# Reordering the routing tail of the audio tower kernel: slot tables, block owners, expert-bias adds and the start of the expert loop

A Trainium2 kernel in raw Bass, reviewed for correctness before it was run.

## The reference

~~~python
import numpy as np
import jax
import jax.numpy as jnp
def _softmax(x, axis=-1):
    return jax.nn.softmax(x, axis=axis)
def _gelu(x):
    return jax.nn.gelu(x, approximate=True)
def _silu(x):
    return jax.nn.silu(x)
def _sigmoid(x):
    return jax.nn.sigmoid(x)
def _layernorm(x, axis=-1, eps=1e-05):
    m = jnp.mean(x, axis=axis, keepdims=True)
    v = jnp.var(x, axis=axis, keepdims=True)
    return (x - m) / jnp.sqrt(v + eps)
def _scatter_add(tgt, idx, src, axis=0):
    return tgt.at[idx].add(src)
def _segment_sum(src, seg, n):
    return jax.ops.segment_sum(src, seg, n)
kernel_name = 'mk_audio_tower_d1_tok_audfeat768_r4_5dee88'
def setup_inputs(seed: int=0):
    np.random.seed(seed)
    _w = jnp.asarray
    def _rec_inputs():
        import jax
        import jax.numpy as jnp
        _rk = jax.random.key(seed)
        x = -0.000253961 + 1 * jax.random.normal(jax.random.fold_in(_rk, 1), (64, 90, 250), jnp.float32)
        return x
    x = _rec_inputs()
    def _L0_tok_setup():
        import jax, jax.numpy as jnp
        import numpy as np
        CHANNELS = 90
        PATCH = 16
        EMBED = 192
        key = jax.random.key(seed)
        k_x, k_w, k_b = jax.random.split(key, 3)
        in_feat = CHANNELS * PATCH
        x = jax.random.normal(k_x, (128, CHANNELS, 512), dtype=jnp.float32)
        bound = 1.0 / np.sqrt(in_feat)
        W = jax.random.uniform(k_w, (EMBED, in_feat), dtype=jnp.float32, minval=-bound, maxval=bound)
        b = jax.random.uniform(k_b, (EMBED,), dtype=jnp.float32, minval=-bound, maxval=bound)
        return {'x': x, 'W': W, 'b': b}
    _L0_tok_all = _L0_tok_setup()
    _L0_tok_in = {k: v for k, v in _L0_tok_all.items() if k in ('W', 'b')}
    del _L0_tok_all
    def _L0_attn_setup():
        import math
        import jax, jax.numpy as jnp
        import numpy as np
        B, N, D_IN, D_OUT = (8, 512, 192, 192)
        key = jax.random.key(seed)
        k1, k2, k3 = jax.random.split(key, 3)
        x = jax.random.normal(k1, (B, N, D_IN), dtype=jnp.float32)
        W_qkv = jax.random.normal(k2, (D_IN, 3 * D_OUT), dtype=jnp.float32) * (1.0 / math.sqrt(D_IN))
        b_qkv = jax.random.normal(k3, (3 * D_OUT,), dtype=jnp.float32) * 0.02
        return {'x': x, 'W_qkv': W_qkv, 'b_qkv': b_qkv}
    _L0_attn_all = _L0_attn_setup()
    _L0_attn_in = {k: v for k, v in _L0_attn_all.items() if k in ('W_qkv', 'b_qkv')}
    del _L0_attn_all
    def _L0_ffn_setup():
        import jax, jax.numpy as jnp
        import numpy as np
        E = 16
        K = 4
        H = 192
        I = 384
        LIMIT = 7.0
        ALPHA = 1.702
        EPS = 1e-05
        def rmsnorm(x, scale):
            xf = x.astype(jnp.float32)
            inv = jax.lax.rsqrt(jnp.mean(xf * xf, axis=-1, keepdims=True) + EPS)
            return (xf * inv).astype(x.dtype) * scale
        def swiglu(x, limit=LIMIT, alpha=ALPHA):
            x_glu = x[..., ::2]
            x_lin = x[..., 1::2]
            x_glu = jnp.minimum(x_glu, limit)
            x_lin = jnp.clip(x_lin, -limit, limit)
            return x_glu * jax.nn.sigmoid(alpha * x_glu) * (x_lin + 1.0)
        key = jax.random.key(seed)
        ks = jax.random.split(key, 7)
        s = 0.02
        return {'x': jax.random.normal(ks[0], (2, 256, H), dtype=jnp.float32), 'norm_scale': jnp.ones((H,), dtype=jnp.float32), 'gate_w': jax.random.normal(ks[1], (E, H), dtype=jnp.float32) * s, 'gate_b': jnp.zeros((E,), dtype=jnp.float32), 'mlp1_w': jax.random.normal(ks[2], (E, 2 * I, H), dtype=jnp.float32) * s, 'mlp1_b': jax.random.normal(ks[3], (E, 2 * I), dtype=jnp.float32) * s, 'mlp2_w': jax.random.normal(ks[4], (E, H, I), dtype=jnp.float32) * s, 'mlp2_b': jax.random.normal(ks[5], (E, H), dtype=jnp.float32) * s}
    _L0_ffn_all = _L0_ffn_setup()
    _L0_ffn_in = {k: v for k, v in _L0_ffn_all.items() if k in ('norm_scale', 'gate_w', 'gate_b', 'mlp1_w', 'mlp1_b', 'mlp2_w', 'mlp2_b')}
    del _L0_ffn_all
    return {'x': x, 'L0_tok_W': _L0_tok_in['W'], 'L0_tok_b': _L0_tok_in['b'], 'L0_attn_W_qkv': _L0_attn_in['W_qkv'], 'L0_attn_b_qkv': _L0_attn_in['b_qkv'], 'L0_ffn_norm_scale': _L0_ffn_in['norm_scale'], 'L0_ffn_gate_w': _L0_ffn_in['gate_w'], 'L0_ffn_gate_b': _L0_ffn_in['gate_b'], 'L0_ffn_mlp1_w': _L0_ffn_in['mlp1_w'], 'L0_ffn_mlp1_b': _L0_ffn_in['mlp1_b'], 'L0_ffn_mlp2_w': _L0_ffn_in['mlp2_w'], 'L0_ffn_mlp2_b': _L0_ffn_in['mlp2_b']}
def reference(x, L0_tok_W, L0_tok_b, L0_attn_W_qkv, L0_attn_b_qkv, L0_ffn_norm_scale, L0_ffn_gate_w, L0_ffn_gate_b, L0_ffn_mlp1_w, L0_ffn_mlp1_b, L0_ffn_mlp2_w, L0_ffn_mlp2_b):
    import jax
    import jax.numpy as jnp
    def _L0_tok_ref(x, W, b):
        import jax, jax.numpy as jnp
        import numpy as np
        CHANNELS = 90
        PATCH = 16
        EMBED = 192
        B, C, T = x.shape
        n = T // PATCH
        patches = x[:, :, :n * PATCH].reshape(B, C, n, PATCH)
        patches = patches.transpose(0, 2, 1, 3).reshape(B, n, C * PATCH)
        return jnp.einsum('bnf,ef->bne', patches, W) + b
    def _L0_attn_ref(x, W_qkv, b_qkv):
        import math
        import jax, jax.numpy as jnp
        import numpy as np
        B, N, D_IN, D_OUT = (8, 512, 192, 192)
        d_out = D_OUT
        qkv = jnp.einsum('bnd,de->bne', x, W_qkv) + b_qkv
        q = qkv[:, :, :d_out]
        k = qkv[:, :, d_out:2 * d_out]
        v = qkv[:, :, 2 * d_out:3 * d_out]
        scale = 1.0 / math.sqrt(d_out)
        scores = jnp.einsum('bqd,bkd->bqk', q, k) * scale
        attn = jax.nn.softmax(scores, axis=-1)
        context = jnp.einsum('bqk,bkd->bqd', attn, v)
        return context
    def _L0_ffn_ref(x, norm_scale, gate_w, gate_b, mlp1_w, mlp1_b, mlp2_w, mlp2_b):
        import jax, jax.numpy as jnp
        import numpy as np
        E = 16
        K = 4
        H = 192
        I = 384
        LIMIT = 7.0
        ALPHA = 1.702
        EPS = 1e-05
        def rmsnorm(x, scale):
            xf = x.astype(jnp.float32)
            inv = jax.lax.rsqrt(jnp.mean(xf * xf, axis=-1, keepdims=True) + EPS)
            return (xf * inv).astype(x.dtype) * scale
        def swiglu(x, limit=LIMIT, alpha=ALPHA):
            x_glu = x[..., ::2]
            x_lin = x[..., 1::2]
            x_glu = jnp.minimum(x_glu, limit)
            x_lin = jnp.clip(x_lin, -limit, limit)
            return x_glu * jax.nn.sigmoid(alpha * x_glu) * (x_lin + 1.0)
        B, T, _ = x.shape
        t = rmsnorm(x, norm_scale)
        g = jnp.einsum('bth,eh->bte', t, gate_w) + gate_b
        top_vals, top_idx = jax.lax.top_k(g, K)
        route_w = jax.nn.softmax(top_vals, axis=-1)
        t_flat = t.reshape(B * T, H)
        idx_flat = top_idx.reshape(B * T, K)
        w_flat = route_w.reshape(B * T, K)
        onehot = jax.nn.one_hot(idx_flat, E, dtype=t_flat.dtype)
        comb = jnp.einsum('nke,nk->ne', onehot, w_flat)
        h = jnp.einsum('nh,ech->nec', t_flat, mlp1_w) + mlp1_b
        a = swiglu(h)
        y = jnp.einsum('nec,ehc->neh', a, mlp2_w) + mlp2_b
        out_flat = jnp.einsum('neh,ne->nh', y, comb)
        return x + out_flat.reshape(B, T, H)
    h = _L0_tok_ref(x, L0_tok_W, L0_tok_b)
    h = h + _L0_attn_ref(_layernorm(h, axis=-1), L0_attn_W_qkv, L0_attn_b_qkv)
    h = h + _L0_ffn_ref(_layernorm(h, axis=-1), L0_ffn_norm_scale, L0_ffn_gate_w, L0_ffn_gate_b, L0_ffn_mlp1_w, L0_ffn_mlp1_b, L0_ffn_mlp2_w, L0_ffn_mlp2_b)
    return h
_drawn_inputs = setup_inputs
def setup_inputs(seed=0):
    import zlib
    import numpy as np
    out = dict(_drawn_inputs(seed))
    spreads = {'L0_ffn_norm_scale': (1.0, 0.6), 'L0_ffn_gate_b': (0.0, 0.71)}
    factors = {'L0_ffn_gate_w': 3.405,
     'L0_ffn_mlp1_w': 3.057,
     'L0_ffn_mlp1_b': 8.0,
     'L0_ffn_mlp2_w': 2.977,
     'L0_ffn_mlp2_b': 8.0}
    for name, (base, spread) in spreads.items():
        noise = np.random.default_rng([zlib.crc32(name.encode()), seed]).standard_normal(out[name].shape)
        drawn = base * np.exp(spread * noise) if base else spread * noise
        out[name] = jnp.asarray(drawn.astype(out[name].dtype))
    for name, factor in factors.items():
        out[name] = (out[name] * factor).astype(out[name].dtype)
    return out
~~~

## The kernel before

This version passed the check below.

Parts that the change does not touch are left out, as marked.

~~~python
from contextlib import ExitStack
import concourse.bass as bass
from concourse import mybir
F32 = mybir.dt.float32
F16 = mybir.dt.float16
I32 = mybir.dt.int32
U32 = mybir.dt.uint32
ALU = mybir.AluOpType
ACT = mybir.ActivationFunctionType
AX = mybir.AxisListType
CLIPS, CHANNELS, PATCH, SEQ = 64, 90, 16, 15
TOKENS = CLIPS * SEQ
TILES = 8
TT = TOKENS // TILES
FEAT = CHANNELS * PATCH
FC = 12
FK = FEAT // FC
H = 192
HC = 2
HK = H // HC
E, K, I = 16, 4, 384
IC = I // 128
SLOTS = 128
SLOT_BITS = 7
MT = TOKENS * K // SLOTS + E - 1
PAIRS = TILES * K
AHEAD = 2
EPS = 1e-5
LIMIT, ALPHA = 7.0, 1.702
SCALE = 1.0 / float(H) ** 0.5
OFF_CLIP = -1.0e30
ROW = 2 * H - 128 + E
W1E = HC * 2 * I
HF = 128
HR = H - HF
ROWE = 2 * I + I
BIASES = 2 * IC
W2E = IC * H
RING = 3
GATHERS = 4
GROUP = 4
SETTLED = 12
HELD = 2
FIRST = (0, 2, 6, FC)
EARLY = TILES - 2
POOL_EVERY = 3
def audio_tower_kernel(nc, x, tok_w, tok_b, qkv_w, qk_b, v_b, norm_scale, gate_w, gate_b,
                       w1, b1, w2, b2, out):
    ctx = ExitStack()
    with ctx:
        def sb(name, shape, dt=F32):
            return ctx.enter_context(nc.sbuf_tensor(name, shape, dt))
        def sem(name):
            return ctx.enter_context(nc.semaphore(name))
        t_rows = nc.dram_tensor("t_rows", (TOKENS, ROW), F32).ap()
        w1_sb = sb("w1_sb", [128, E * ROWE])
        b1_rows = sb("b1_rows", [E * BIASES, 128])
        b1_sb = sb("b1_sb", [128, E * BIASES])
        bias_now = sb("bias_now", [128, 2, BIASES])
        w2_sb = sb("w2_sb", [128, E * W2E])
        tokw = sb("tokw", [128, FC * H])
        tokw_sb = tokw[0:FK, :].rearrange("p (c n) -> p c n", c=FC)
        qkvw = sb("qkvw", [128, HC * (3 * H + 2)])
        qkvw_sb = qkvw[0:HK, :].rearrange("p (c n) -> p c n", c=HC)
        gatew_sb = sb("gatew_sb", [HK, HC, E])
        b2_sb = sb("b2_sb", [E, H])
        tokb_sb = sb("tokb_sb", [TT, H])
        vb_sb = sb("vb_sb", [TT, H])
        qkb_sb = sb("qkb_sb", [HK, 4])
        nscale_sb = sb("nscale_sb", [TT, H])
        gateb_sb = sb("gateb_sb", [TT, E])
        ident = sb("ident", [128, 128])
        clip_mask = sb("clip_mask", [TT, TT])
        before = sb("before", [TT, SLOTS], F16)
        ones = sb("ones", [TT, SLOTS], F16)
        iota_e = sb("iota_e", [TT, E])
        iota_s = sb("iota_s", [TT, SLOTS], F16)
        token_id = sb("token_id", [TT, TILES])
        pad_row = sb("pad_row", [SLOTS, 2])
# ... lines 80 to 134 left out
        iota_c = sb("iota_c", [E, MT])
        ended = sb("ended", [E, MT], F16)
        o = K * TILES * E
        pos_i = qkvw[0:TT, o:o + 3 * PAIRS].bitcast(I32).rearrange("p (a c) -> p a c", a=3)
        pos_lo = qkvw[0:TT, o + 3 * PAIRS:o + 4 * PAIRS]
        pos_hi = qkvw[0:TT, o + 4 * PAIRS:o + 5 * PAIRS].bitcast(F16)[:, 0:PAIRS]
        owner = sb("owner", [1, -(-MT // GROUP) * GROUP], I32)
        pad_now = sb("pad_now", [SLOTS, MT])
        get_row = sb("get_row", [SLOTS, MT], U32)
        put_row = sb("put_row", [SLOTS, MT], U32)
        xg = [hn_all[:, c * ROW:(c + 1) * ROW] for c in range(GATHERS)]
        ysb_all = sb("ysb_all", [128, RING * H])
        ysb = [ysb_all[:, c * H:(c + 1) * H] for c in range(RING)]
        weight = sb("weight", [SLOTS, GATHERS])
        xT = sb("xT", [128, 2, 2, SLOTS])
        glu, lin, sig, gs = (ln2_all[:, n * I:(n + 1) * I] for n in range(4))
        aT = tokw[:, 2 * nh:2 * nh + 2 * I].rearrange("p (b n) -> p b n", b=2)
        x_ring = x_sb.rearrange("p (r c t) -> p r c t", r=RING, c=FC)
        half = x_sb.bitcast(F16)
        nl = PAIRS * SLOTS
        nr = PAIRS * MT
        lo_hot = half[:, 0:nl].rearrange("p (c s) -> p c s", c=PAIRS)
        hi_val = half[:, nl:nl + 2 * nr].rearrange("p (c v m) -> p c v m", c=PAIRS, v=2)
        o = (nl + 2 * nr) // 2
        stage = x_all[:, 0:2 * ROWE].rearrange("p (b n) -> p b n", b=2)
        landed = x_sb[0:1, o:o + 2 * MT].bitcast(I32).rearrange("p (b m) -> p b m", b=2)
        before_it = x_sb[0:1, o + 2 * MT:o + 2 * (2 * MT + RING)].bitcast(I32).rearrange("p (b m) -> p b m", b=2)
        o += 2 * (2 * MT + RING)
        owned = x_sb[0:1, o:o + MT].bitcast(I32)
        bank = [ctx.enter_context(nc.psum_tensor(f"bank{n}", [128, 512], F32)) for n in range(8)]
        ps_emb = [bank[int(i == 1)][0:TT, 0:H] for i in range(TILES)]
# ... lines 166 to 198 left out
        N_SMALL = 5
# ... lines 200 to 248 left out
        s_cTc = sem("s_cTc")
        s_b2 = sem("s_b2")
        s_b2c = sem("s_b2c")
        s_cntc = sem("s_cntc")
        s_cnt = sem("s_cnt")
        s_end = sem("s_end")
        s_ended = sem("s_ended")
        s_own = sem("s_own")
        s_owner = sem("s_owner")
        s_apart = sem("s_apart")
        s_free = sem("s_free")
        s_uses = sem("s_uses")
        s_pos = sem("s_pos")
        s_hi = sem("s_hi")
        s_hi_val = sem("s_hi_val")
        s_hot = sem("s_hot")
        s_hot_pool = sem("s_hot_pool")
        s_rows = sem("s_rows")
        s_table = sem("s_table")
        s_base = sem("s_base")
        s_got = [sem(f"s_got{c}") for c in range(GATHERS)]
        s_put = [sem(f"s_put{c}") for c in range(RING)]
        s_base_out = sem("s_base_out")
# ... lines 272 to 293 left out
        def _(sp):
            for n in range(len(FIRST) - 1):
                c = slice(FIRST[n], FIRST[n + 1])
                sp.dma_start(tokw_sb[:, c, :], tok_w[:, c, :]).then_inc(s_first[n], 16)
                sp.dma_start(x_ring[:, 0, c], x[0][:, c, :]).then_inc(s_first[n], 16)
            def load_expert(e):
                o, q = e * ROWE, HF - HK
                sp.dma_start(w1_sb[0:HK, o:o + 2 * I], w1[e][:, 0:2 * I]).then_inc(s_w[e], 16)
                sp.dma_start(w1_sb[HK:HF, o:o + 2 * I], w1[e][0:q, 2 * I:4 * I]).then_inc(s_w[e], 16)
                for part in range(2):
                    sp.dma_start(w1_sb[HR * part:HR * part + HR, o + 2 * I:o + 3 * I],
                                 w1[e][q:HK, (2 + part) * I:(3 + part) * I]).then_inc(s_w[e], 16)
                sp.dma_start(w2_sb[:, e * W2E:(e + 1) * W2E], w2[e]).then_inc(s_w[e], 16)
            sp.dma_start(tokb_sb[:, :], tok_b.broadcast_to([TT, H])).then_inc(s_tokb, 16)
            sp.dma_start(qkvw_sb[:, :, 0:3 * H + 1], qkv_w).then_inc(s_qkvw, 16)
            sp.dma_start(qkb_sb[:, :], qk_b).then_inc(s_qkvw, 16)
            sp.dma_start(vb_sb[:, :], v_b.broadcast_to([TT, H])).then_inc(s_small, 16)
            for i in range(1, TILES):
                if i >= RING:
                    sp.wait_ge(s_emb, i - RING + 1)
                sp.dma_start(x_ring[:, i % RING], x[i]).then_inc(s_x[i % RING], 16)
                if i == 1:
                    sp.dma_start(nscale_sb[:, :], norm_scale.broadcast_to([TT, H])).then_inc(s_small, 16)
                    sp.dma_start(gateb_sb[:, :], gate_b.broadcast_to([TT, E])).then_inc(s_small, 16)
                    sp.dma_start(gatew_sb[:, :, :], gate_w).then_inc(s_small, 16)
                    sp.dma_start(b2_sb[:, :], b2).then_inc(s_small, 16)
                if i == RING:
                    sp.dma_start(b1_rows[:, :], b1.rearrange("o e (a n) -> (o e a) n", n=128)).then_inc(s_b1, 16)
                if i > RING:
                    load_expert(i - RING - 1)
            for e in range(TILES - RING - 1, E - HELD):
                load_expert(e)
            for e in range(E - HELD):
                sp.wait_ge(s_w[e], 16 * 5)
                sp.sem_inc(s_ready, 1)
            sp.wait_ge(s_b2c, 4)
            sp.dma_start(out[0:TOKENS, :].rearrange("(i p) n -> p i n", p=TT), h[:, :, :]).then_inc(s_base_out, 16)
            for m in range(GATHERS - 1):
                sp.wait_ge(s_got[m], 16)
            for e in range(E - HELD, E):
                load_expert(e)
            for e in range(E - HELD, E):
                sp.wait_ge(s_w[e], 16 * 5)
                sp.sem_inc(s_ready, 1)
            sp.wait_ge(s_base_out, 16)
            for c in range(RING):
                sp.wait_ge(s_put[c], 16 * len(range(c, MT, RING)))
        @block.gpsimd
        def _(pool):
            n = 0
            def link(ins):
                nonlocal n
                n += 1
                ins.then_inc(s_pool, 1)
                pool.wait_ge(s_pool, n)
            g = nc.gpsimd
            link(g.memset(eps_sb[:, :], EPS))
            link(g.memset(minus_half[:, :], -0.5))
            link(g.memset(ident[:, :], 0.0))
            g.affine_select(out=ident[:, :], in_=ident[:, :], compare_op=ALU.not_equal, fill=1.0, base=0,
                            pattern=[[-1, 128]], channel_multiplier=1).then_inc(s_const, 1)
            link(g.memset(clip_mask[:, :], 0.0))
            cm = clip_mask[:, :].rearrange("p (b w) -> p b w", w=SEQ)
            link(g.affine_select(out=cm, in_=cm, compare_op=ALU.is_ge, fill=OFF_CLIP, base=0,
                                 pattern=[[-SEQ, TT // SEQ], [0, SEQ]], channel_multiplier=1))
            g.affine_select(out=cm, in_=cm, compare_op=ALU.is_ge, fill=OFF_CLIP, base=SEQ - 1,
                            pattern=[[SEQ, TT // SEQ], [0, SEQ]], channel_multiplier=-1).then_inc(s_const, 1)
            g.memset(ones[:, :], 1.0).then_inc(s_const, 1)
            link(g.memset(before[:, :], 1.0))
            g.affine_select(out=before[:, :], in_=before[:, :], compare_op=ALU.is_ge, fill=0.0, base=-1,
# ... lines 364 to 374 left out
            def root(i):
                pool.wait_ge(s_stat, i + 1)
                link(g.tensor_tensor(var_eps[:, i:i + 1], mv[:, i, 1:2], eps_sb[:, :], ALU.add))
                g.tensor_tensor(rstd[:, i:i + 1], var_eps[:, i:i + 1], minus_half[:, 0:1], ALU.pow).then_inc(s_rstd, 1)
            def v_bias(i):
                pool.wait_ge(s_hn, i + 1)
                g.tensor_tensor(h[:, i, :], h[:, i, :], vb_sb[:, :], ALU.add).then_inc(s_vb, 1)
            def root2(i):
                pool.wait_ge(s_stat2, i + 1)
                link(g.tensor_scalar(var2[:, i, 1:2], mv2[:, i, 1:2], 1.0 + EPS, EPS * EPS, ALU.mult, ALU.add))
                g.tensor_tensor(rstd2[:, i, 1:2], var2[:, i, 1:2], minus_half[:, 0:1], ALU.pow).then_inc(s_rms, 1)
                link(g.tensor_tensor(var2[:, i, 0:1], mv2[:, i, 1:2], eps_sb[:, :], ALU.add))
                g.tensor_tensor(rstd2[:, i, 0:1], var2[:, i, 0:1], minus_half[:, 0:1], ALU.pow).then_inc(s_rstd2, 1)
            def add_norm2(i):
                pool.wait_ge(s_rstd2, i + 1)
                link(g.tensor_scalar(ln2[:, i, :], h[:, i, :], mv2[:, i, 0:1], rstd2[:, i, 0:1],
                                     ALU.subtract, ALU.mult))
                pool.wait_ge(s_u, i + 1)
                g.tensor_tensor(h[:, i, :], h[:, i, :], ln2[:, i, :], ALU.add).then_inc(s_base, 1)
            for i in range(AHEAD):
                root(i)
# ... lines 396 to 410 left out
            for k in range(K):
                ins = g.tensor_tensor(comb_prod[:, k], hot[:, :, k, :],
                                      route[:, :, k].unsqueeze(2).to_broadcast([TT, TILES, E]), ALU.mult)
            link(ins)
            link(g.tensor_tensor(comb_prod[:, 0:2], comb_prod[:, 0:2], comb_prod[:, 2:4], ALU.add))
            g.tensor_tensor(comb[:, :, :], comb_prod[:, 0], comb_prod[:, 1], ALU.add).then_inc(s_comb, 1)
            pool.wait_ge(s_pos, 1)
            for c in range(POOL_EVERY - 1, PAIRS, POOL_EVERY):
                g.tensor_scalar(lo_hot[:, c, :], iota_s[:, :], pos_lo[:, c:c + 1], None,
                                ALU.is_equal).then_inc(s_hot_pool, 1)
            def gather(m, slot):
                g.indirect_dma_start(out=xg[slot], out_offset=None, in_=t_rows,
                                     in_offset=bass.IndirectOffsetOnAxis(ap=get_row[:, m:m + 1], axis=0),
                                     ).then_inc(s_got[slot], 16)
            def scatter(m):
                held = [(back, pool.value_load(landed[0:1, back - 1, m:m + 1], min_val=16, max_val=16 * (MT // RING + 1)))
                        for back in (1, 2) if m >= back + RING]
                for back in (1, 2):
                    if back <= m < back + RING:
                        pool.wait_ge(s_put[(m - back) % RING], 16)
                for back, uses in held:
                    pool.wait_ge(s_put[(m - back) % RING], uses)
                    pool.sem_inc(s_free, 1)
                pool.wait_ge(s_yc, m + 1)
                g.indirect_dma_start(out=out,
                                     out_offset=bass.IndirectOffsetOnAxis(ap=put_row[:, m:m + 1], axis=0),
                                     in_=ysb[m % RING], in_offset=None, compute_op=ALU.add,
                                     bounds_check=TOKENS - 1, oob_is_err=False,
                                     ).then_inc(s_put[m % RING], 16)
            for back in (1, 2):
                g.iota(before_it[:, back - 1, :], pattern=[[16, MT // RING + 1], [0, RING]],
                       base=0, channel_multiplier=0).then_inc(s_uses, 1)
            pool.wait_ge(s_table, 1)
            pool.wait_ge(s_trow, 16 * (2 * TILES + 1))
            for m in range(GATHERS - 1):
                gather(m, m)
            for j in range(MT):
                m = j + GATHERS - 1
                if m < MT:
                    if j > 0:
# ... lines 451 to 453 left out
                if j > 0:
                    if j == 1:
                        pool.wait_ge(s_table, 3)
                        pool.wait_ge(s_base_out, 16)
                    scatter(j - 1)
            scatter(MT - 1)
        @block.scalar
        def _(act):
# ... lines 462 to 523 left out
            a.activation(gs[:, 0:1], pad_row[:, 0:1], ACT.Silu)
            act.wait_ge(s_owner, 1)
            experts = []
            def copy_xT(j):
# ... lines 528 to 531 left out
            def copy_weight(j):
                if j >= GATHERS:
                    act.wait_ge(s_yc, j + 1 - GATHERS)
                slot = j % GATHERS
                a.activation(weight[:, slot:slot + 1], xg[slot][:, bass.ds(experts[j] + H + HR, 1)], ACT.Copy,
                             scale=1.0 / ALPHA).then_inc(s_weight, 1)
            def stage_half(j):
                if j == 0:
                    act.wait_ge(s_rows, 1)
                act.wait_ge(s_here, min(j, SETTLED) + 1)
                if j >= 2:
# ... lines 543 to 571 left out
        def _(dve):
# ... lines 573 to 587 left out
            def embed(i):
                dve.wait_ge(s_emb, i + 1)
                d.tensor_tensor(h[:, i, :], ps_emb[i], tokb_sb[:, :], ALU.add).then_inc(s_h, 1)
                dve.wait_ge(s_h, i + 1)
                link(d.bn_stats(bn[:, i, :], h[:, i, :]))
                d.bn_aggr(mv[:, i, :], bn[:, i, :]).then_inc(s_stat, 1)
            def normalise(i):
                dve.wait_ge(s_rstd, i + 1)
                d.tensor_scalar(hn[:, i, :], h[:, i, :], mv[:, i, 0:1], rstd[:, i:i + 1],
                                ALU.subtract, ALU.mult).then_inc(s_hn, 1)
            def scores(i):
                dve.wait_ge(s_s, i + 1)
# ... lines 600 to 602 left out
                d.scalar_tensor_tensor(out=sm[:, :], in0=ps_s, scalar=v[:, i % 2, H:H + 1], in1=clip_mask[:, :],
                                       op0=ALU.add, op1=ALU.add).then_inc(s_sm, 1)
                if i >= 1:
                    d.reciprocal(rsum[:, i - 1:i], psums[:, i - 1:i]).then_inc(s_rsum, 1)
                dve.wait_ge(s_sm, i + 1)
                d.tensor_reduce(nmax[:, i:i + 1], sm[:, :], AX.X, ALU.max, negate=True).then_inc(s_nmax, 1)
            def copy_key(i):
                dve.wait_ge(s_key, i + 1)
                if i >= 2:
                    dve.wait_ge(s_s, i - 1)
                d.scalar_tensor_tensor(out=key[:, i % 2], in0=ps_key, scalar=SCALE,
                                       in1=fold_k[:, :].unsqueeze(2).to_broadcast([HK, HC, TT]),
                                       op0=ALU.mult, op1=ALU.add).then_inc(s_keyc, 1)
            def add_gate_bias(j):
                dve.wait_ge(s_gate, j + 1)
                dve.wait_ge(s_rms, j + 1)
                d.scalar_tensor_tensor(out=logits[:, j, :], in0=ps_gate[j], scalar=rstd2[:, j, 1:2],
                                       in1=gateb_sb[:, :], op0=ALU.mult, op1=ALU.add).then_inc(s_logit, 1)
            def largest(j):
                dve.wait_ge(s_logit, j + 1)
# ... lines 623 to 626 left out
            def residual_and_pick(i, j):
# ... lines 628 to 630 left out
                d.scalar_tensor_tensor(out=h[:, i, :], in0=ps_o, scalar=rsum[:, i:i + 1], in1=h[:, i, :],
                                       op0=ALU.mult, op1=ALU.add).then_inc(s_h2, 1)
                if j >= 0:
                    add_gate_bias(j)
# ... lines 635 to 646 left out
                d.scalar_tensor_tensor(out=uc[:, i % 2, :], in0=h[:, i, :], scalar=mv2[:, i, 0:1],
                                       in1=nscale_sb[:, :], op0=ALU.subtract, op1=ALU.mult).then_inc(s_u, 1)
            def normalise2(i):
                dve.wait_ge(s_rms, i + 1)
                dve.wait_ge(s_u, i + 1)
                d.tensor_scalar(hn[:, i, :], uc[:, i % 2, :], rstd2[:, i, 1:2], None, ALU.mult).then_inc(s_t, 1)
            for i in range(AHEAD):
                embed(i)
                normalise(i)
            def biases():
# ... lines 657 to 659 left out
                d.tensor_copy(c[:, :, 0, :], p[:, :, 0, :])
                d.tensor_scalar(c[:, :, 1, :], p[:, :, 1, :], 1.0, None, ALU.add).then_inc(s_b1c, 1)
            def hots(lo, hi):
                c = slice(K * lo, K * hi)
                link(d.tensor_copy(topif[:, lo:hi, :], topi[:, lo:hi, 0:K]))
                link(d.tensor_tensor(hot3[:, c], topif[:, lo:hi, :].rearrange("p i k -> p (i k)").unsqueeze(2)
                                     .to_broadcast([TT, K * (hi - lo), E]),
                                     iota_e[:, :].unsqueeze(1).to_broadcast([TT, K * (hi - lo), E]), ALU.is_equal))
                with nc.allow_low_precision("counts of 0 and 1 are exact"):
                    d.tensor_reduce(mask[:, lo:hi, :], hot[:, lo:hi, :, :].rearrange("p i k e -> p i e k"), AX.X,
                                    ALU.add).then_inc(s_mask, 1)
            dve.wait_ge(s_const, 2)
            dve.wait_ge(s_small, 16 * N_SMALL)
            dve.wait_ge(s_foldc, 4)
            d.tensor_scalar(clip_mask[:, :], clip_mask[:, :], fold_1[:, :], None, ALU.add).then_inc(s_mask_c, 1)
            dve.wait_ge(s_mask_c, 1)
            for i in range(TILES + 2):
# ... lines 677 to 699 left out
            d.tensor_tensor(dv[:, :, :], top[:, :, 0:K], top[:, :, 0:1].to_broadcast([TT, TILES, K]),
                            ALU.subtract).then_inc(s_dv, 1)
            their_experts(TILES - 2)
            their_experts(TILES - 1)
            dve.wait_ge(s_topi, TILES)
            hots(EARLY, TILES)
            dve.wait_ge(s_ev, 1)
            link(d.tensor_reduce(es[:, :], ev[:, :, :], AX.X, ALU.add))
            link(d.reciprocal(es[:, :], es[:, :]))
            d.tensor_tensor(route[:, :, :], ev[:, :, :], es[:, :].unsqueeze(2).to_broadcast([TT, TILES, K]),
                            ALU.mult).then_inc(s_route, 1)
            dve.wait_ge(s_cnt, 1)
            link(d.tensor_scalar(cnt_i[:, 0, :], ps_cnt, float(SLOTS - 1), None, ALU.add))
            link(d.tensor_scalar(cnt_i[:, 1, :], cnt_i[:, 0, :], SLOT_BITS, None, ALU.arith_shift_right))
            d.tensor_copy(cnt_t[:, :], cnt_i[:, 1, :]).then_inc(s_cntc, 1)
            dve.wait_ge(s_rank, 1)
            link(d.tensor_tensor(prod, hot, ps_rank.rearrange("p (i e) -> p i e", e=E).unsqueeze(2)
                                 .to_broadcast([TT, TILES, K, E]), ALU.mult))
            with nc.allow_low_precision("whole numbers"):
                link(d.tensor_reduce(pos_i[:, 0, :], prod3, AX.X, ALU.add))
            d.tensor_scalar(pos_i[:, 1, :], pos_i[:, 0, :], SLOTS - 1, None, ALU.bitwise_and)
            link(d.tensor_scalar(pos_i[:, 2, :], pos_i[:, 0, :], SLOT_BITS, None, ALU.arith_shift_right))
            d.tensor_copy(pos_lo, pos_i[:, 1, :]).then_inc(s_pos, 1)
            link(d.tensor_copy(pos_hi, pos_i[:, 2, :]))
            d.tensor_tensor(hi_val[:, :, 1, :], pos_hi.unsqueeze(2).to_broadcast([TT, PAIRS, MT]),
                            iota_s[:, 0:MT].unsqueeze(1).to_broadcast([TT, PAIRS, MT]),
                            ALU.is_equal).then_inc(s_hi, 1)
            dve.wait_ge(s_end, 1)
            link(d.tensor_copy(cnt_c[:, :], ps_end))
            d.tensor_scalar(ended[:, :], iota_c[:, :], cnt_c[:, 0:1], None, ALU.is_ge).then_inc(s_ended, 1)
            for c in [c for c in range(PAIRS) if c % POOL_EVERY < POOL_EVERY - 1]:
                d.tensor_scalar(lo_hot[:, c, :], iota_s[:, :], pos_lo[:, c:c + 1], None,
                                ALU.is_equal).then_inc(s_hot, 1)
            dve.wait_ge(s_own, 1)
            d.tensor_scalar(owner[:, 0:MT], ps_owner, float(E - 1), None, ALU.min).then_inc(s_owner, 1)
            d.tensor_copy(owned[:, :], ps_owner).then_inc(s_owner, 1)
            dve.wait_ge(s_base, TILES)
            for q in range(4):
                dve.wait_ge(s_b2, q + 1)
                d.tensor_tensor(h[:, 2 * q:2 * q + 2, :], h[:, 2 * q:2 * q + 2, :], ps_b2[q],
                                ALU.add).then_inc(s_b2c, 1)
            dve.wait_ge(s_rows, 1)
            d.tensor_copy(get_row[:, :], ps_rows[:, 0:MT]).then_inc(s_table, 1)
            link(d.tensor_scalar(pad_now[:, :], ps_rows[:, MT:2 * MT], pad_row[:, 1:2], pad_row[:, 0:1],
                                 ALU.mult, ALU.add))
            d.tensor_tensor(put_row[:, :], pad_now[:, :], ps_rows[:, 0:MT], ALU.add).then_inc(s_table, 1)
            dve.wait_ge(s_owner, 2)
            for back in (1, 2):
                d.tensor_tensor(landed[:, back - 1, back:MT], owned[:, back:MT], owned[:, 0:MT - back],
                                ALU.not_equal).then_inc(s_apart, 1)
            dve.wait_ge(s_apart, 2)
            dve.wait_ge(s_uses, 2)
            for back in (1, 2):
                ins = d.scalar_tensor_tensor(out=landed[:, back - 1, back:MT], in0=landed[:, back - 1, back:MT],
                                             scalar=16.0, in1=before_it[:, back - 1, 0:MT - back],
                                             op0=ALU.mult, op1=ALU.add)
            ins.then_inc(s_table, 1)
            experts = []
            def stage_rest(j):
                dve.wait_ge(s_here, min(j, SETTLED) + 1)
                if j >= 2:
                    dve.wait_ge(s_up, j - 1)
                if j % GROUP == 0:
                    experts.extend(owners(mybir.EngineType.DVE, j // GROUP))
                d.tensor_copy(stage[:, j % 2, 2 * I:3 * I],
                              w1_sb[:, bass.ds(experts[j] * ROWE + 2 * I, I)]).then_inc(s_stage_1, 1)
                if j >= 2:
                    dve.wait_ge(s_linc, j - 1)
                d.tensor_copy(bias_now[:, j % 2, :],
                              b1_sb[:, bass.ds(experts[j] * BIASES, BIASES)]).then_inc(s_bias, 1)
            biases()
            dve.wait_ge(s_b1c, 1)
            stage_rest(0)
            for j in range(MT):
                if j + 1 < MT:
                    stage_rest(j + 1)
                ps_glu, ps_lin = ps_up[j % 2]
                dve.wait_ge(s_up, j + 1)
                dve.wait_ge(s_bias, j + 1)
                if j >= 1:
                    dve.wait_ge(s_gs, j)
                for m in range(IC):
                    c = slice(m * SLOTS, (m + 1) * SLOTS)
                    ins = d.tensor_scalar(glu[:, c], ps_glu[:, c], bias_now[:, j % 2, m:m + 1], LIMIT, ALU.add, ALU.min)
                ins.then_inc(s_gluc, 1)
                if j >= 1:
                    dve.wait_ge(s_a, j)
                for m in range(IC):
                    c = slice(m * SLOTS, (m + 1) * SLOTS)
                    ins = d.tensor_scalar(lin[:, c], ps_lin[:, c], bias_now[:, j % 2, IC + m:IC + m + 1], LIMIT + 1.0,
                                          ALU.add, ALU.min)
                ins.then_inc(s_linc, 1)
                dve.wait_ge(s_linc, j + 1)
                dve.wait_ge(s_gs, j + 1)
                if j >= 2:
                    dve.wait_ge(s_y, j - 1)
                d.scalar_tensor_tensor(out=aT[:, j % 2], in0=lin, scalar=1.0 - LIMIT, in1=gs,
                                       op0=ALU.max, op1=ALU.mult).then_inc(s_a, 1)
        @block.tensor
        def _(pe):
            t = nc.tensor
# ... lines 801 to 861 left out
            def context(i):
                pe.wait_ge(s_pTc, i + 1)
                pe.wait_ge(s_vc, i + 1)
                if i >= 1:
                    pe.wait_ge(s_h2, i)
                t.matmul(ps_o, probT[:, :], v[:, i % 2, 0:H], start=True, stop=True).then_inc(s_o, 1)
            def turn_t(i):
                pe.wait_ge(s_u, i + 1)
# ... lines 870 to 882 left out
            def count(lo, hi):
                for i in range(lo, hi):
                    ins = t.matmul(ps_cnt, mask[:, i, :], ones[:, 0:TT], start=(i == 0), stop=(i == TILES - 1))
                return ins
            embed(0)
# ... lines 888 to 915 left out
            pe.wait_ge(s_mask, 1)
            count(0, EARLY)
            pe.wait_ge(s_mask, 2)
            count(EARLY, TILES).then_inc(s_cnt, 1)
            m2 = mask[:, :, :].rearrange("p i e -> p (i e)")
            t.matmul(ps_rank, before[:, 0:TT], m2, start=True, stop=False)
            for s in range(1, TILES):
                t.matmul(ps_rank[:, s * E:TILES * E], ones[:, 0:TT], m2[:, 0:(TILES - s) * E],
                         start=False, stop=False)
            pe.wait_ge(s_cntc, 1)
            t.matmul(ps_rank, cnt_t[:, :], lower[:, :, :].rearrange("p i e -> p (i e)"),
                     start=False, stop=True).then_inc(s_rank, 1)
            t.matmul(ps_end, upto[:, :], cnt_t[:, 0:1], start=True, stop=True).then_inc(s_end, 1)
            pe.wait_ge(s_comb, 1)
            pe.wait_ge(s_logit, TILES)
            for n in range(2):
                for i in range(4):
                    ins = t.transpose(ps_cT[n][:, i, :], comb[:, 4 * n + i, :], ident[0:TT, 0:TT])
                ins.then_inc(s_cT, 1)
            def bias2(q):
                pe.wait_ge(s_cTc, q // 2 + 1)
                for i in range(2):
                    ins = t.matmul(ps_b2[q][:, i, :], combT[:, 2 * q + i, :], b2_sb[:, :],
                                   start=True, stop=True)
                ins.then_inc(s_b2, 1)
            bias2(0)
            bias2(1)
            pe.wait_ge(s_ended, 1)
            t.matmul(ps_owner, ones[0:E, 0:1], ended[:, :], start=True, stop=True).then_inc(s_own, 1)
            pe.wait_ge(s_pos, 1)
            for q in range(2, 4):
                bias2(q)
            for c in range(PAIRS):
                if c % K == 0:
                    by_pool = (c + K) // POOL_EVERY
                    pe.wait_ge(s_hot, c + K - by_pool)
                    pe.wait_ge(s_hot_pool, by_pool)
                    pe.wait_ge(s_hi_val, c // K + 1)
                ins = t.matmul(ps_rows, lo_hot[:, c, :], hi_val[:, c, :, :],
                               start=(c == 0), stop=(c == PAIRS - 1))
            ins.then_inc(s_rows, 1)
            pe.wait_ge(s_owner, 2)
            pe.wait_ge(s_b1, 16)
            t.transpose(ps_b1, b1_rows[:, :], ident[0:E * BIASES, 0:E * BIASES]).then_inc(s_b1T, 1)
            experts = []
            def turn_x(j):
                pe.wait_ge(s_got[j % GATHERS], 16 * (j // GATHERS + 1))
                t.transpose(ps_xT[:, 0, :], xg[j % GATHERS][:, 0:HF], ident[:, :])
                t.transpose(ps_xT[:, 1, :], xg[j % GATHERS][:, HF:HF + 2 * HR],
                            ident[:, :]).then_inc(s_xT, 1)
            def here(j):
                if j < SETTLED:
                    pe.wait_ge(s_ready, pe.value_load(owner[0:1, j:j + 1], min_val=0, max_val=E - 1) + 1)
                if j == SETTLED:
                    pe.wait_ge(s_ready, E)
                if j <= SETTLED:
                    pe.sem_inc(s_here, 1)
            def up(j):
                b = j % 2
                for part in range(2):
                    for m in range(IC):
                        o = part * I + m * 128
                        t.matmul(ps_up[b][part][:, m * SLOTS:(m + 1) * SLOTS], stage[:, b, o:o + 128], xT[:, b, 0, :],
                                 start=(m == 0), stop=False, skip_group_check=True)
                for m in range(IC):
                    for part in range(2):
                        rows = slice(HR * part, HR * part + HR)
                        o = 2 * I + m * 128
                        ins = t.matmul(ps_up[b][part][:, m * SLOTS:(m + 1) * SLOTS], stage[rows, b, o:o + 128],
                                       xT[rows, b, 1, :], start=False, stop=True, skip_group_check=True)
                return ins
            def down(j):
                pe.wait_ge(s_a, j + 1)
                if j >= 1:
                    pe.wait_ge(s_yc, j)
                for c in range(IC):
                    ins = t.matmul(ps_y, aT[:, j % 2, c * SLOTS:(c + 1) * SLOTS], w2_sb[:, bass.ds(experts[j] * W2E + c * H, H)],
                                   start=(c == 0), stop=(c == IC - 1))
                ins.then_inc(s_y, 1)
            pe.wait_ge(s_owner, 1)
            here(0)
            here(1)
            pe.wait_ge(s_b2c, 1)
            turn_x(0)
            experts.extend(owners(mybir.EngineType.PE, 0))
            for j in range(MT):
                if j + 2 < MT:
                    here(j + 2)
                pe.wait_ge(s_stage_0, j + 1)
                pe.wait_ge(s_stage_1, j + 1)
                pe.wait_ge(s_xTc, j + 1)
                if j >= 2:
                    pe.wait_ge(s_gluc, j - 1)
                    pe.wait_ge(s_linc, j - 1)
                up(j).then_inc(s_up, 1)
                if j + 1 < MT:
                    if (j + 1) % GROUP == 0:
                        experts.extend(owners(mybir.EngineType.PE, (j + 1) // GROUP))
                    if j == 0:
                        pe.wait_ge(s_b2c, 4)
                    turn_x(j + 1)
                if j >= 1:
                    down(j - 1)
            down(MT - 1)
def kernel(**inputs):
    import numpy as np
    import concourse.bacc as bacc
    from concourse.bass_utils import run_bass_kernel_spmd
    a = {k: np.asarray(v) for k, v in inputs.items()}
    x = a["x"][:, :, :SEQ * PATCH].reshape(TILES, CLIPS // TILES, CHANNELS, SEQ, PATCH)
# ... lines 1026 to 1049 left out
    args = [nc.dram_tensor(k, v.shape, mybir.dt.from_np(v.dtype), kind="ExternalInput").ap()
            for k, v in arrays.items()]
    out = nc.dram_tensor("out", (TOKENS + SLOTS, H), F32, kind="ExternalOutput").ap()
# ... lines 1053 to 1056 left out
~~~

## The change

The change shortens the path from the routing ranks to the first gathered expert block. The Vector engine builds the one-hot slots and `get_row` before the block owners, so the gathers start early. The expert-bias adds and the `landed` table move behind the first weight staging, and the Tensor engine fills its waits with `bias2(2)` and `bias2(3)`. The Pool engine takes one one-hot in four instead of one in three, and the base output DMA goes out only after the first three gathers have landed.

~~~diff
--- before.py
+++ after.py
@@ -42,9 +42,10 @@
 SETTLED = 12
 HELD = 2
 FIRST = (0, 2, 6, FC)
 EARLY = TILES - 2
-POOL_EVERY = 3
+POOL_EVERY = 4
+LANDED = 3
 def audio_tower_kernel(nc, x, tok_w, tok_b, qkv_w, qk_b, v_b, norm_scale, gate_w, gate_b,
                        w1, b1, w2, b2, out):
     ctx = ExitStack()
     with ctx:
@@ -325,12 +326,12 @@
                 load_expert(e)
             for e in range(E - HELD):
                 sp.wait_ge(s_w[e], 16 * 5)
                 sp.sem_inc(s_ready, 1)
+            for m in range(LANDED):
+                sp.wait_ge(s_got[m], 16)
             sp.wait_ge(s_b2c, 4)
             sp.dma_start(out[0:TOKENS, :].rearrange("(i p) n -> p i n", p=TT), h[:, :, :]).then_inc(s_base_out, 16)
-            for m in range(GATHERS - 1):
-                sp.wait_ge(s_got[m], 16)
             for e in range(E - HELD, E):
                 load_expert(e)
             for e in range(E - HELD, E):
                 sp.wait_ge(s_w[e], 16 * 5)
@@ -723,38 +724,22 @@
             link(d.tensor_copy(pos_hi, pos_i[:, 2, :]))
             d.tensor_tensor(hi_val[:, :, 1, :], pos_hi.unsqueeze(2).to_broadcast([TT, PAIRS, MT]),
                             iota_s[:, 0:MT].unsqueeze(1).to_broadcast([TT, PAIRS, MT]),
                             ALU.is_equal).then_inc(s_hi, 1)
+            for c in [c for c in range(PAIRS) if c % POOL_EVERY < POOL_EVERY - 1]:
+                d.tensor_scalar(lo_hot[:, c, :], iota_s[:, :], pos_lo[:, c:c + 1], None,
+                                ALU.is_equal).then_inc(s_hot, 1)
             dve.wait_ge(s_end, 1)
             link(d.tensor_copy(cnt_c[:, :], ps_end))
             d.tensor_scalar(ended[:, :], iota_c[:, :], cnt_c[:, 0:1], None, ALU.is_ge).then_inc(s_ended, 1)
-            for c in [c for c in range(PAIRS) if c % POOL_EVERY < POOL_EVERY - 1]:
-                d.tensor_scalar(lo_hot[:, c, :], iota_s[:, :], pos_lo[:, c:c + 1], None,
-                                ALU.is_equal).then_inc(s_hot, 1)
+            dve.wait_ge(s_rows, 1)
+            d.tensor_copy(get_row[:, :], ps_rows[:, 0:MT]).then_inc(s_table, 1)
             dve.wait_ge(s_own, 1)
             d.tensor_scalar(owner[:, 0:MT], ps_owner, float(E - 1), None, ALU.min).then_inc(s_owner, 1)
             d.tensor_copy(owned[:, :], ps_owner).then_inc(s_owner, 1)
-            dve.wait_ge(s_base, TILES)
-            for q in range(4):
-                dve.wait_ge(s_b2, q + 1)
-                d.tensor_tensor(h[:, 2 * q:2 * q + 2, :], h[:, 2 * q:2 * q + 2, :], ps_b2[q],
-                                ALU.add).then_inc(s_b2c, 1)
-            dve.wait_ge(s_rows, 1)
-            d.tensor_copy(get_row[:, :], ps_rows[:, 0:MT]).then_inc(s_table, 1)
             link(d.tensor_scalar(pad_now[:, :], ps_rows[:, MT:2 * MT], pad_row[:, 1:2], pad_row[:, 0:1],
                                  ALU.mult, ALU.add))
             d.tensor_tensor(put_row[:, :], pad_now[:, :], ps_rows[:, 0:MT], ALU.add).then_inc(s_table, 1)
-            dve.wait_ge(s_owner, 2)
-            for back in (1, 2):
-                d.tensor_tensor(landed[:, back - 1, back:MT], owned[:, back:MT], owned[:, 0:MT - back],
-                                ALU.not_equal).then_inc(s_apart, 1)
-            dve.wait_ge(s_apart, 2)
-            dve.wait_ge(s_uses, 2)
-            for back in (1, 2):
-                ins = d.scalar_tensor_tensor(out=landed[:, back - 1, back:MT], in0=landed[:, back - 1, back:MT],
-                                             scalar=16.0, in1=before_it[:, back - 1, 0:MT - back],
-                                             op0=ALU.mult, op1=ALU.add)
-            ins.then_inc(s_table, 1)
             experts = []
             def stage_rest(j):
                 dve.wait_ge(s_here, min(j, SETTLED) + 1)
                 if j >= 2:
@@ -769,8 +754,24 @@
                               b1_sb[:, bass.ds(experts[j] * BIASES, BIASES)]).then_inc(s_bias, 1)
             biases()
             dve.wait_ge(s_b1c, 1)
             stage_rest(0)
+            dve.wait_ge(s_owner, 2)
+            for back in (1, 2):
+                d.tensor_tensor(landed[:, back - 1, back:MT], owned[:, back:MT], owned[:, 0:MT - back],
+                                ALU.not_equal).then_inc(s_apart, 1)
+            dve.wait_ge(s_apart, 2)
+            dve.wait_ge(s_uses, 2)
+            for back in (1, 2):
+                ins = d.scalar_tensor_tensor(out=landed[:, back - 1, back:MT], in0=landed[:, back - 1, back:MT],
+                                             scalar=16.0, in1=before_it[:, back - 1, 0:MT - back],
+                                             op0=ALU.mult, op1=ALU.add)
+            ins.then_inc(s_table, 1)
+            dve.wait_ge(s_base, TILES)
+            for q in range(4):
+                dve.wait_ge(s_b2, q + 1)
+                d.tensor_tensor(h[:, 2 * q:2 * q + 2, :], h[:, 2 * q:2 * q + 2, :], ps_b2[q],
+                                ALU.add).then_inc(s_b2c, 1)
             for j in range(MT):
                 if j + 1 < MT:
                     stage_rest(j + 1)
                 ps_glu, ps_lin = ps_up[j % 2]
@@ -939,13 +940,8 @@
                                    start=True, stop=True)
                 ins.then_inc(s_b2, 1)
             bias2(0)
             bias2(1)
-            pe.wait_ge(s_ended, 1)
-            t.matmul(ps_owner, ones[0:E, 0:1], ended[:, :], start=True, stop=True).then_inc(s_own, 1)
-            pe.wait_ge(s_pos, 1)
-            for q in range(2, 4):
-                bias2(q)
             for c in range(PAIRS):
                 if c % K == 0:
                     by_pool = (c + K) // POOL_EVERY
                     pe.wait_ge(s_hot, c + K - by_pool)
@@ -953,9 +949,12 @@
                     pe.wait_ge(s_hi_val, c // K + 1)
                 ins = t.matmul(ps_rows, lo_hot[:, c, :], hi_val[:, c, :, :],
                                start=(c == 0), stop=(c == PAIRS - 1))
             ins.then_inc(s_rows, 1)
-            pe.wait_ge(s_owner, 2)
+            pe.wait_ge(s_ended, 1)
+            t.matmul(ps_owner, ones[0:E, 0:1], ended[:, :], start=True, stop=True).then_inc(s_own, 1)
+            bias2(2)
+            pe.wait_ge(s_owner, 1)
             pe.wait_ge(s_b1, 16)
             t.transpose(ps_b1, b1_rows[:, :], ident[0:E * BIASES, 0:E * BIASES]).then_inc(s_b1T, 1)
             experts = []
             def turn_x(j):
@@ -991,11 +990,11 @@
                 for c in range(IC):
                     ins = t.matmul(ps_y, aT[:, j % 2, c * SLOTS:(c + 1) * SLOTS], w2_sb[:, bass.ds(experts[j] * W2E + c * H, H)],
                                    start=(c == 0), stop=(c == IC - 1))
                 ins.then_inc(s_y, 1)
-            pe.wait_ge(s_owner, 1)
             here(0)
             here(1)
+            bias2(3)
             pe.wait_ge(s_b2c, 1)
             turn_x(0)
             experts.extend(owners(mybir.EngineType.PE, 0))
             for j in range(MT):
~~~

## The check

The check is the build for the chip, then a run in the instruction-level simulator with its race detector on. The run must end, and the outputs must be finite and agree with the reference within bounds. The ways it can end:

A. it passes
B. a data race: two accesses to the same memory (SBUF, PSUM or DRAM) that nothing orders, a PSUM bank conflict among them
C. a semaphore race: a wait that different increments can meet, or an increment or clear that is not ordered with a wait and can change what the wait sees
D. deadlock or hang: instructions wait on each other for ever, whether the build finds the cycle, the simulator stops, or the run times out
E. NaN or inf turns up in an output or on the way
F. wrong values: finite, but they differ from the reference by more than the check allows
G. a read of memory that was never written or still holds another tile's data, or an access out of bounds
H. the build refuses the kernel: no space, an operand or instruction that the hardware rules do not allow, or a check of the builder such as low-precision accumulation
I. the chip stops the program with an error

## The review, before the run

The bank assignments lie in lines that are not shown. They are inferred here from what the earlier, passing order allowed.

**One-hot counts.** With `POOL_EVERY = 4`, Pool writes c = 3, 7, ..., 31, which is 8 increments, and Vector writes the other 24. At c = 0 the Tensor engine asks for `s_hot` 3 and `s_hot_pool` 1. At c = 28 it asks for 24 and 8. These agree. `pos_lo` is complete before `lo_hot` reads it, because the later `link(d.tensor_copy(pos_hi, ...))` is waited on.

**Deadlock.** Vector publishes `s_ended` before it waits for `s_rows`, and the rows matmuls no longer need `s_ended`. `stage_rest(0)` needs `s_here` 1, which comes after `s_owner` 1 and before `bias2(3)`. SP waits for three gathers, which need only `s_table` 1 and `s_trow`. A cycle through `here(1)`, `s_ready`, SP's `s_b2c` wait and `bias2(3)` would need `owner[1]` to be 14 or more, which about 240 pairs per expert rules out.

**SBUF reuse.** `stage` covers columns 0 to 2304 and overlaps `lo_hot` and `hi_val`. Vector has waited for `s_rows` before `stage_rest(0)`, and ScalarE waits for it in `stage_half(0)`. `landed`, `before_it` and `owned` occupy 3488 to 3719, clear of `stage`. Vector's register load of `owner` now precedes its own `dve.wait_ge(s_owner, 2)`. It is still ordered through the Tensor engine's `s_owner` wait and `s_here`.

**Table semaphore.** `get_row`, `put_row` and `landed` still raise `s_table` to 1, 2 and 3 in program order on one engine.

**Expert-bias banks.** The first `s_stage_1` increment used to imply that all four bias adds were done, and now it does not. The explicit waits remain: `s_b2c` 1 before `turn_x(0)`, and 4 before `turn_x(1)`, `up(1)` and `down(0)`. That pattern fits `ps_xT` on the first bias bank and `ps_up[1]` and `ps_y` on the other three. `up(0)` would conflict only if `ps_up[0]` used one of those three.

**Rows bank.** `ps_end` is now read while the rows matmuls may run, because `lo_hot` precedes that read. The rows matmuls also no longer follow the `s_cTc` 2 wait. Either matters only if `ps_rows` shares a bank with `ps_end` or `ps_cT[1]`. The old order ruled out sharing between `ps_rows` and the owner, b1 or bias banks.

**Owner bank: least trusted.** The old code had `pe.wait_ge(s_owner, 2)` directly before the `ps_b1` transpose, and a separate `pe.wait_ge(s_owner, 1)` before `here(0)`. The second wait covers the data in `owner`. The first can only protect PSUM: the second increment belongs to `d.tensor_copy(owned[:, :], ps_owner)`, whose result the Tensor engine never reads. Later PSUM writes were already behind `s_b2c` 1, so the write it protected was `ps_b1`. This points strongly to `ps_b1` and `ps_owner` sharing a bank.

The new code waits only for `s_owner` 1, which the `owner` instruction raises. The `owned` copy is issued next and reads `ps_owner` again. Meanwhile the Tensor engine passes the wait, finds `s_b1` long since met, and transposes into `ps_b1`. Nothing orders that write after the `owned` read. `ps_b1` covers all 128 partitions and `ps_owner` sits on partition 0, so a shared bank means a shared quadrant. The Trainium skill's PSUM page says two engines in one bank and quadrant at once is a collision even at different columns. Restoring the wait to 2 would close it.

**Numerics.** The arithmetic is unchanged, and the accumulation flags on each group are unchanged.

A 0.33, B 0.55, C 0.02, D 0.04, E 0.01, F 0.02, G 0.01, H 0.01, I 0.01.

Forecast: B

## The result

The version failed with a data race.

~~~text
PsumBankConflict: PSUM bank conflict (core 0): PE WRITE(bank7) and the earlier DVE READ(bank7) both use PSUM bank 7, partitions 0-31, and nothing orders them: the earlier instruction is DVE instruction #184 and engine PE is only synchronized with DVE instructions through #183. Two engines may not access one 2048-byte PSUM bank within the same 32-partition quadrant at the same time, reads included and whether or not their bytes overlap (here partitions 0-0 on DVE and 0-127 on PE): the bank is one single-ported RAM per partition and the hardware does not arbitrate. On trn2 the NEFF runs to completion and NRT reports TRAINIUM_NC_ERROR_TYPE_PSUM_COLLISION (NRT_EXEC_COMPLETED_WITH_ERR, code 1004), a colliding read can return corrupted data and a colliding Activation or DVE write is mostly dropped; measured for every pairing of a PE write, an Activation read or write and a DVE read or write in one block, clean across quadrants and across banks. Order the two with a semaphore wait, or put them on different banks. (neuron-cc's scheduler fences such pairs, in a pass concourse does not run; Tile serializes the accesses to each PSUM bank.)
Prior Instruction I-3571 : DVE TensorCopy out=[dt.int32@x_all_set+3674:[[4320, 1], [1, 45]]] in=[dt.float32@bank7_set+1:[[512, 1], [1, 45]]]  update:S[s_owner]++1
Current Instruction I-5643 :  PE Matmult wait:S[s_b1]>=16 out=[dt.float32@bank7_set+64:[[512, 128], [1, 96]]] in=[dt.float32@ident_set:[[128, 96], [1, 96]], dt.float32@b1_rows_set:[[128, 96], [1, 128]]] start_tensor_calc=True stop_tensor_calc=True is_transpose=True tile_size=(128, 128) tile_position=(0, 0)  update:S[s_b1T]++1
~~~

## The repair

A later version passed the same check. Against the failing version:

~~~diff
--- before.py
+++ after.py
@@ -947,19 +947,19 @@
                     pe.wait_ge(s_hot, c + K - by_pool)
                     pe.wait_ge(s_hot_pool, by_pool)
                     pe.wait_ge(s_hi_val, c // K + 1)
                 ins = t.matmul(ps_rows, lo_hot[:, c, :], hi_val[:, c, :, :],
                                start=(c == 0), stop=(c == PAIRS - 1))
             ins.then_inc(s_rows, 1)
             pe.wait_ge(s_ended, 1)
             t.matmul(ps_owner, ones[0:E, 0:1], ended[:, :], start=True, stop=True).then_inc(s_own, 1)
             bias2(2)
-            pe.wait_ge(s_owner, 1)
+            pe.wait_ge(s_owner, 2)
             pe.wait_ge(s_b1, 16)
             t.transpose(ps_b1, b1_rows[:, :], ident[0:E * BIASES, 0:E * BIASES]).then_inc(s_b1T, 1)
             experts = []
             def turn_x(j):
                 pe.wait_ge(s_got[j % GATHERS], 16 * (j // GATHERS + 1))
                 t.transpose(ps_xT[:, 0, :], xg[j % GATHERS][:, 0:HF], ident[:, :])
                 t.transpose(ps_xT[:, 1, :], xg[j % GATHERS][:, HF:HF + 2 * HR],
                             ident[:, :]).then_inc(s_xT, 1)
             def here(j):
~~~

## Why

**The fault.** The change replaced `pe.wait_ge(s_owner, 2)`, which stood directly before the `ps_b1` transpose, with `pe.wait_ge(s_owner, 1)`. It also dropped the later `pe.wait_ge(s_owner, 1)` before `here(0)`. In effect two waits with different purposes became one, and the lower count was kept.

**What the two counts mean.** The Vector engine raises `s_owner` twice. `d.tensor_scalar(owner[:, 0:MT], ps_owner, ...)` makes it 1 and `d.tensor_copy(owned[:, :], ps_owner)` makes it 2. Both instructions read `ps_owner`. A count of 1 therefore says that the `owner` table is ready. Of the two counts, only 2 says that the Vector engine has finished both reads of `ps_owner`.

**The bank.** The message places both operands in bank 7. The Vector read starts at element 1 and spans 45, which is `MT` = 960 * 4 / 128 + 15. The Tensor write starts at element 64 and spans 96, which is `E * BIASES` = 16 * 6. The columns 1–45 and 64–159 do not overlap. The partitions do: 0 on the Vector side and 0–127 on the Tensor side share the quadrant 0–31, and that is the unit of the rule.

**The order of events.**
1. The Tensor engine issues the `ps_owner` matmul and raises `s_own`, then runs `bias2(2)`.
2. The Vector engine passes `dve.wait_ge(s_own, 1)` and runs the `owner` instruction, which brings `s_owner` to 1. By the message's count this is the last Vector instruction the Tensor engine is known to follow, #183.
3. The Tensor engine may now pass `pe.wait_ge(s_owner, 1)`. Its only other condition is `pe.wait_ge(s_b1, 16)`, a DMA count that says nothing about the Vector engine.
4. The transpose writes `ps_b1`, while the `owned` copy, #184, may still be reading `ps_owner`. The checker reports that nothing orders the pair.

In the earlier version the wait for 2 made the transpose follow that copy.

**The repair.** It consists of one line, `pe.wait_ge(s_owner, 1)` back to `pe.wait_ge(s_owner, 2)`. The second increment is attached to the copy that reads the bank, so the transpose starts only after the read has completed. This is a cure, because the two accesses are now truly ordered. The same wait still covers `owner`, since 2 includes 1.

All other lines of the repair are context. The rest of the reordering was left as it was: the earlier `get_row`, the moved `bias2` calls, the later bias adds, `POOL_EVERY = 4` and SP's moved gather waits. The later version passed the same check with it, so none of it fails the check.

**Not settled.** The declarations of `ps_owner` and `ps_b1` are in lines left out; the shared bank is known from the message. Whether the two accesses would meet in time on hardware was not run, and neither was the time cost of waiting for 2.

## On a chip

Yes, if the two accesses meet in time: the Trainium skill's PSUM page reports `PSUM_COLLISION` (status 1004) for a TensorE write against a VectorE read in one bank and quadrant, disjoint columns included, and says that colliding readers mostly get wrong data. Here the read fills `owned`, from which `landed` takes the semaphore counts that order the scatters, so by the code a bad read could also break that ordering. Whether the accesses would meet on a chip was not run.

## The review in hindsight

The review chose the right letter and the right line. The deciding step was to ask what the old count of 2 was for: "The first can only protect PSUM", because the Tensor engine never reads `owned`. It then asked which PSUM write stood behind that wait and not behind another, and only `ps_b1` was left. From this it inferred the shared bank without seeing the declaration, and it applied the rule by quadrant, not by column. It also named the wait that the repair restored.

One safe verdict was right, but its stated reason was too thin. The deadlock through `here(1)` was closed with "about 240 pairs per expert rules out". That figure is the mean of 3840 pairs over 16 experts and bounds nothing for a given routing. With `bias2(3)` now behind `here(1)`, a real bound is needed, and there is one. As long as each token's four picks are different experts, as `top_k` in the reference makes them, an expert gets at most 960 pairs. Experts 14 and 15 then hold at most 1920, the other 1920 or more fill at least 15 blocks of 128 before expert 14 begins, and `owner[1]` cannot reach 14.

## What to carry to other kernels

When a semaphore count is lowered or two waits are merged, list every increment up to the old count and ask which reads or writes each one closes. A wait may protect a PSUM bank from being overwritten even though the waiting engine never uses the value produced. Compare PSUM accesses of different engines by bank and 32-partition quadrant: disjoint columns still conflict, reads included. If one PSUM result is read twice, another engine's next write to that bank and quadrant must wait for both reads.
